# A change to a kernel

A Trainium2 kernel in Tile for eight cores. Each change is traced through the code before it is run; then its result is given, and at the end why.

## The inputs

From the reference program:

~~~python
kernel_name = 'mk_xattn_seq_d1_seqx_r4_c0c116'
~~~

The reference program's inputs, by name, type and shape, before any split over the cores:

~~~text
x: bfloat16 [64, 256, 320]
ctx_2048: bfloat16 [64, 77, 512]
fside_Bx4x4_0: bfloat16 [64, 4, 4]
L0_xattn_w_q: bfloat16 [320, 320]
L0_xattn_w_k: bfloat16 [512, 320]
L0_xattn_w_v: bfloat16 [512, 320]
L0_xattn_w_k_ip: bfloat16 [512, 320]
L0_xattn_w_v_ip: bfloat16 [512, 320]
L0_xattn_w_out: bfloat16 [320, 320]
L0_xattn_b_out: bfloat16 [320]
~~~

## The kernel

This version passes the check below.

~~~python
import numpy as np
import ml_dtypes
from concourse import mybir
from concourse.libnrt import PhysicalAddress, get_dma_mask_from_physical, logical_to_physical_core_id
BF = mybir.dt.bfloat16
F32 = mybir.dt.float32
ALU = mybir.AluOpType
ACTF = mybir.ActivationFunctionType
SHIFT = 24.0
BIAS = -SHIFT
CORES = ("core_a", "core_b", "hbm")
NB = 8
ENG = mybir.EngineType
ARMS = 256
R_LO, R_HI = 1e-33, 1e32
def _phys(arm, rank):
    lg = arm.logical - arm.logical % 8 + rank
    return logical_to_physical_core_id(lg, arm.node_id_4, trn_type="TRN2")
def _route(arm, src_rank):
    return get_dma_mask_from_physical(_phys(arm, src_rank), _phys(arm, 0))
def input_shard_spec():
    return {
        "x": (CORES, None, None),
        "ctx_2048": (CORES, None, None),
        "fside_Bx4x4_0": (CORES, None, None),
    }
def _consts():
    p = np.arange(128)
    ident = np.eye(128)
    bm = (p[:, None] // 16 == np.arange(8)[None, :]).astype(np.float64)
    t = p % 16
    hsel = p[:, None] // 16 == (np.arange(20) % 8)[None, :]
    vm = np.stack([hsel & (t < 5)[:, None], hsel & ((t >= 5) & (t < 13))[:, None]], 1).reshape(128, 40)
    anym = np.zeros((128, 128))
    for r in range(32):
        anym[r, 32 + r // 4] = 1
    cb = np.concatenate([ident, bm, vm, anym], 1).astype(ml_dtypes.bfloat16)
    cf = np.zeros((128, 22), np.float32)
    cf[:, 0] = (p // 16) % 2 == 0
    cf[:, 1] = (p // 16) % 2 == 1
    cf[:, 2:18] = (np.arange(16) / 15.0).astype(np.float32)[None, :]
    cf[:, 18] = p < 64
    cf[:, 19] = p >= 64
    cf[:, 20] = np.where(t < 5, BIAS, 0.0)
    cb = np.concatenate([cb, cf.view(ml_dtypes.bfloat16)], 1)
    sel = np.zeros((64, 8, 128))
    for c in range(128):
        tt = c % 16
        for b in range(8):
            if 5 <= tt < 9:
                sel[32 + b, b, c] = -200
            elif 9 <= tt < 13:
                sel[4 * b + tt - 9, b, c] = -200
    ind = np.zeros((128, 13, 128))
    for pr in range(10):
        c, s = pr // 4, pr % 4
        tile = 2 * s + c if c < 2 else 8 + s
        for e in range(2):
            ind[[2 * pr + e, 64 + 2 * pr + e], tile, 64 * e : 64 * e + 64] = 1
    for c in range(3):
        for h in range(8 * c, min(20, 8 * c + 8)):
            r = 16 * (h - 8 * c)
            ind[[h, 64 + h], 10 + c, r : r + 5] = 1
            ind[[32 + h, 96 + h], 10 + c, r + 5 : r + 13] = 1
    bf = ml_dtypes.bfloat16
    return cb, sel.astype(bf).reshape(64, 1024), ind.astype(bf).reshape(128, 1664)
def kernel(tc, ins, outs):
    nc = tc.nc
    x_d, c_d, bb_d = ins["x"], ins["ctx_2048"], ins["fside_Bx4x4_0"]
    cb_np, sel_np, ind_np = _consts()
    NCB = cb_np.shape[1]
    cb_d = nc.inline_tensor(cb_np, "cst_bf")
    sel_d = nc.inline_tensor(sel_np, "cst_sel")
    ind_d = nc.inline_tensor(ind_np, "cst_ind")
    from contextlib import ExitStack
    with ExitStack() as st:
        P = st.enter_context(tc.sbuf_pool(name="pers", bufs=1))
        W2 = st.enter_context(tc.sbuf_pool(name="work2", bufs=2))
        PS = st.enter_context(tc.psum_pool(name="ps_s", bufs=3))
        PV = st.enter_context(tc.psum_pool(name="ps_v", bufs=3))
        PM = st.enter_context(tc.psum_pool(name="ps_m", bufs=2))
        cb = P.tile([128, NCB], BF, name="cb")
        sel = P.tile([128, 8, 128], BF, name="sel")
        ident = cb[:, 0:128]
        bm = cb[:, 128:136]
        vm = cb[:, 136:176].rearrange("p (y h) -> p y h", y=2)
        anym = cb[:, 176:304]
        cf = cb[:, 304:348].bitcast(F32)
        cxm = P.tile([128, 4, 512], BF, name="cxm")
        cxt = P.tile([128, 512], BF, name="cxt")
        wk = P.tile([128, 4, 384], BF, name="wk")
        wki = P.tile([128, 4, 384], BF, name="wki")
        wv = P.tile([128, 4, 320], BF, name="wv")
        wvi = P.tile([128, 4, 320], BF, name="wvi")
        wq = P.tile([128, 3, 384], BF, name="wq")
        wo = P.tile([128, 3, 320], BF, name="wo")
        xs = P.tile([128, NB, 2, 384], BF, name="xs")
        bb = P.tile([32, 4], BF, name="bb")
        cTt = P.tile([128, 4, 8, 16], BF, name="cTt")
        cTi = P.tile([128, 4, 8, 16], BF, name="cTi")
        vbf = P.tile([128, 2720], BF, name="vb")
        vb = vbf[:].rearrange("p (b h e d) -> p b h e d", b=8, h=10, e=2)
        vt = P.tile([128, 8, 2, 20, 17], BF, name="vt")
        warm = P.tile([128, 1], F32, name="warm")
        wz = P.tile([128, 256], BF, name="wz")
        obuf = [P.tile([128, 384], BF, name=f"ob{i}") for i in range(4)]
        qTs = [P.tile([128, 3, 256], BF, name=f"qT{i}") for i in range(2)]
        kt = P.tile([128, 3, 8, 8, 16], BF, name="kt")
        mk = P.tile([128, 256], BF, name="mk")
        wq_d, wo_d = ins["L0_xattn_w_q"], ins["L0_xattn_w_out"]
        kcn = "(c p) n -> p c n"
        xv = x_d.rearrange("b (p j) d -> p b j d", j=2)
        cxv = c_d.rearrange("(i e) k c -> e k i c", e=2)
        S, A = nc.sync, nc.scalar
        nc.vector.memset(wz[:], 0.0)
        nc.vector.memset(xs[:, 0, :, 320:384], 0.0)
        nc.vector.memset(warm[:], 0.0)
        nc.scalar.activation(warm[:], warm[:], ACTF.Exp)
        nc.vector.memset(cxt[96:128, :], 0.0)
        S.dma_start(out=cb[:], in_=cb_d[:, :])
        A.dma_start(out=xs[:, 0, :, 0:320], in_=xv[:, 0, :, :])
        nc.gpsimd.dma_start(out=bb[:], in_=bb_d.rearrange("b m c -> (b m) c"))
        S.dma_start(out=cxm[0:64, :, :], in_=cxv[0, 0:64, :, :])
        A.dma_start(out=cxm[64:128, :, :], in_=cxv[1, 0:64, :, :])
        S.dma_start(out=wk[:, :, 0:320], in_=ins["L0_xattn_w_k"].rearrange(kcn, p=128))
        A.dma_start(out=wq[:, 0:2, 0:320], in_=wq_d[0:256, :].rearrange(kcn, p=128))
        S.dma_start(out=wq[0:64, 2, 0:320], in_=wq_d[256:320, :])
        S.dma_start(out=cxt[0:104, :], in_=c_d[:, 64:77, :])
        S.dma_start(out=wki[:, :, 0:320], in_=ins["L0_xattn_w_k_ip"].rearrange(kcn, p=128))
        nc.vector.memset(mk[64:128, :], 0.0)
        nc.vector.memset(wk[:, :, 320:384], 0.0)
        nc.vector.memset(wq[:, :, 320:384], 0.0)
        nc.vector.memset(wq[64:128, 2, :], 0.0)
        nc.gpsimd.memset(cTt[:], 0.0)
        nc.gpsimd.memset(cTi[:], 0.0)
        for t in qTs:
            nc.gpsimd.memset(t[64:128, 2, :], 0.0)
        S.dma_start(out=sel[0:64, :, :], in_=sel_d.rearrange("p (b c) -> p b c", b=8))
        S.dma_start(out=wv[:], in_=ins["L0_xattn_w_v"].rearrange(kcn, p=128))
        S.dma_start(out=wvi[:], in_=ins["L0_xattn_w_v_ip"].rearrange(kcn, p=128))
        S.dma_start(out=xs[:, 1, :, 0:320], in_=xv[:, 1, :, :])
        S.dma_start(out=kt[64:128, 2, :, :, :], in_=sel_d.rearrange("p (b h t) -> p b h t", b=8, t=16))
        S.dma_start(out=wo[:, 0, :], in_=wo_d[0:128, :])
        S.dma_start(out=wo[0:32, 1, :], in_=wo_d[256:288, :])
        S.dma_start(out=wo[32:128, 1, :], in_=wo_d[128:224, :])
        S.dma_start(out=wo[0:32, 2, :], in_=wo_d[224:256, :])
        S.dma_start(out=wo[32:64, 2, :], in_=wo_d[288:320, :])
        for b in range(2, NB):
            S.dma_start(out=xs[:, b, :, 0:320], in_=xv[:, b, :, :])
        cT = P.tile([128, 4, 512], BF, name="cT")
        kb = P.tile([128, 3, 8, 2, 64], BF, name="kb")
        vts = P.tile([128, 320], BF, name="vts")
        kts = P.tile([128, 3, 8, 16], BF, name="kts")
        rep = P.tile([128, 8, 8, 16], BF, name="rep")
        def warm_pe(n):
            wp = PS.tile([128, 2, 256], F32, name="s")
            for _ in range(n):
                nc.tensor.matmul(wp[:, 0, :], lhsT=wz[:, 0:128], rhs=wz[:], start=True, stop=True)
        def ctx_t():
            for i in range(4):
                pool, nm = (PM, "m") if i < 2 else (PV, "v")
                tp = pool.tile([128, 4, 128], BF, name=nm)
                for c in range(4):
                    nc.tensor.transpose(tp[:, c, :], cxm[:, i, c * 128 : (c + 1) * 128], ident)
                if i % 2:
                    nc.scalar.copy(cT[:, :, i * 128 : (i + 1) * 128], tp[:])
                else:
                    nc.vector.tensor_copy(cT[:, :, i * 128 : (i + 1) * 128], tp[:])
        def tail_t():
            tp = PM.tile([128, 4, 128], BF, name="m")
            for c in range(4):
                nc.tensor.transpose(tp[:, c, :], cxt[:, c * 128 : (c + 1) * 128], ident)
            tpv = tp[:, :, 0:104].rearrange("p c (b t) -> p c b t", b=8)
            nc.vector.tensor_copy(cTt[:, :, :, 0:5], tpv[:, :, :, 0:5])
            nc.vector.tensor_copy(cTi[:, :, :, 5:13], tpv[:, :, :, 5:13])
        def k_main(c):
            kp = PV.tile([128, 512], F32, name="v")
            for k in range(4):
                nc.tensor.matmul(kp[:], lhsT=wk[:, k, c * 128 : (c + 1) * 128], rhs=cT[:, k, :], start=k == 0, stop=k == 3)
            kpv = kp[:].rearrange("p (b k) -> p b k", b=8)
            for e in range(2):
                if c == 1:
                    nc.vector.tensor_scalar(kb[:, c, :, e, :], kpv, cf[:, e : e + 1], None, ALU.mult)
                else:
                    nc.scalar.activation(kb[:, c, :, e, :], kpv, ACTF.Copy, scale=cf[:, e : e + 1])
        def k_tail(c):
            kp = PV.tile([128, 128], F32, name="v")
            for k in range(4):
                nc.tensor.matmul(kp[:], lhsT=wk[:, k, c * 128 : (c + 1) * 128], rhs=cTt[:, k, :, :].rearrange("p b t -> p (b t)"), start=k == 0, stop=False)
            for k in range(4):
                nc.tensor.matmul(kp[:], lhsT=wki[:, k, c * 128 : (c + 1) * 128], rhs=cTi[:, k, :, :].rearrange("p b t -> p (b t)"), start=False, stop=k == 3)
            n = 64 if c == 2 else 128
            nc.scalar.copy(kts[0:n, c, :, :], kp[0:n, :].rearrange("p (b t) -> p b t", b=8))
        def kt_stage(b):
            for n, c0, c1 in ((128, 0, 2), (64, 2, 3)):
                nc.gpsimd.tensor_tensor(
                    out=kt[0:n, c0:c1, b, :, :],
                    in0=kts[0:n, c0:c1, b, :].unsqueeze(2).to_broadcast([n, c1 - c0, 8, 16]),
                    in1=bm[0:n, :].unsqueeze(1).unsqueeze(3).to_broadcast([n, c1 - c0, 8, 16]),
                    op=ALU.mult,
                )
        def v_tail():
            vp = PM.tile([128, 320], F32, name="m")
            for k in range(4):
                nc.tensor.matmul(vp[:], lhsT=cTt[:, k, :, :].rearrange("p b t -> p (b t)"), rhs=wv[:, k, :], start=k == 0, stop=False)
            for k in range(4):
                nc.tensor.matmul(vp[:], lhsT=cTi[:, k, :, :].rearrange("p b t -> p (b t)"), rhs=wvi[:, k, :], start=False, stop=k == 3)
            nc.scalar.copy(vts[:], vp[:])
        wxy = P.tile([32, 4, 16], F32, name="wxy")
        bbf = P.tile([32, 4], F32, name="bbf")
        ins_t = P.tile([32, 256], BF, name="ins_t")
        def masks():
            V = nc.gpsimd
            V.tensor_copy(bbf[:], bb[:])
            grid = cf[0:32, 2:18]
            for a in range(2):
                V.tensor_scalar(wxy[:, a, :], grid, bbf[:, a : a + 1], None, ALU.is_ge)
                V.tensor_scalar(wxy[:, 2 + a, :], grid, bbf[:, 2 + a : 3 + a], None, ALU.is_le)
            V.tensor_tensor(wxy[:, 0:2, :], wxy[:, 0:2, :], wxy[:, 2:4, :], ALU.mult)
            V.tensor_tensor(
                out=ins_t[:].rearrange("p (j y x) -> p j y x", j=2, y=16),
                in0=wxy[:, 1, :].unsqueeze(1).unsqueeze(3).to_broadcast([32, 2, 16, 8]),
                in1=wxy[:, 0, :].rearrange("p (x j) -> p j x", j=2).unsqueeze(2).to_broadcast([32, 2, 16, 8]),
                op=ALU.mult,
            )
        def masks2():
            cp = PM.tile([128, 256], F32, name="m")
            nc.tensor.matmul(cp[:], lhsT=anym[0:32, :], rhs=ins_t[:], start=True, stop=True)
            nc.vector.tensor_scalar(mk[0:64, :], cp[0:64, :], 1.0, 200.0, ALU.min, ALU.mult)
            nc.vector.tensor_scalar(mk[0:32, :], ins_t[:], -200.0, 200.0, ALU.mult, ALU.add)
            for t in qTs:
                nc.vector.tensor_copy(t[64:128, 2, :], mk[0:64, :])
        def late_fill():
            nc.gpsimd.memset(wki[:, :, 320:384], 0.0)
            nc.gpsimd.memset(xs[:, 1:NB, :, 320:384], 0.0)
            nc.gpsimd.memset(sel[64:128, :, :], 0.0)
            nc.gpsimd.memset(wo[64:128, 2, :], 0.0)
            nc.gpsimd.memset(vbf[:].bitcast(mybir.dt.uint32), 0)
            for o in obuf:
                nc.gpsimd.memset(o[:, 321:384], 0.0)
                nc.gpsimd.memset(o[:, 320:321], 1.0)
        def ones():
            for e in range(2):
                nc.gpsimd.tensor_copy(
                    vb[:, :, :, e, 16],
                    cf[:, 18 + e : 19 + e].unsqueeze(2).to_broadcast([128, 8, 10]),
                )
            for y in range(2):
                nc.gpsimd.tensor_copy(vt[:, :, y, :, 16], vm[:, y, :].unsqueeze(1).to_broadcast([128, 8, 20]))
            nc.gpsimd.tensor_copy(rep[:], ident.rearrange("p (b t) -> p b t", b=8).unsqueeze(2).to_broadcast([128, 8, 8, 16]))
        def v_stage(b):
            vp = PM.tile([128, 512], F32, name="m")
            for e in range(2):
                for k in range(4):
                    nc.tensor.matmul(
                        vp[64 * e : 64 * e + 64, 0:160],
                        lhsT=cT[:, k, b * 64 : b * 64 + 64],
                        rhs=wv[:, k, :].rearrange("p (h e d) -> p h e d", e=2, d=16)[:, :, e, :],
                        start=k == 0, stop=k == 3)
            nc.tensor.matmul(vp[:, 160:480], lhsT=rep[:, b, :, :].rearrange("p h t -> p (h t)"), rhs=vts[:], start=True, stop=True)
            for e in range(2):
                nc.scalar.copy(
                    vb[64 * e : 64 * e + 64, b, :, e, 0:16],
                    vp[64 * e : 64 * e + 64, 0:160].rearrange("p (h d) -> p h d", d=16))
            vr = W2.tile([128, 320], BF, name="vr")
            nc.scalar.copy(vr[:], vp[:, 160:480])
            nc.gpsimd.tensor_tensor(
                out=vt[:, b, :, :, 0:16],
                in0=vr[:].rearrange("p (h d) -> p h d", d=16).unsqueeze(1).to_broadcast([128, 2, 20, 16]),
                in1=vm.unsqueeze(3).to_broadcast([128, 2, 20, 16]),
                op=ALU.mult)
        rz = P.tile([128, NB, 2, 2, 20], F32, name="rz")
        osb = P.tile([128, NB, 640], BF, name="osb")
        def a_stage(b):
            tp = PM.tile([128, 3, 256], BF, name="m")
            for j in range(2):
                for c in range(3):
                    nc.tensor.transpose(tp[:, c, j * 128 : (j + 1) * 128], xs[:, b, j, c * 128 : (c + 1) * 128], ident)
            xT = W2.tile([128, 3, 256], BF, name="xT")
            nc.vector.tensor_copy(xT[:], tp[:])
            return xT
        def q_stage(b, xT):
            qT = qTs[b % 2]
            def half(cs):
                qp = PM.tile([128, len(cs), 256], F32, name="m")
                for i, c in enumerate(cs):
                    for k in range(3):
                        nc.tensor.matmul(qp[:, i, :], lhsT=wq[:, k, c * 128 : (c + 1) * 128], rhs=xT[:, k, :], start=k == 0, stop=k == 2)
                n = 64 if cs[0] == 2 else 128
                nc.scalar.copy(qT[0:n, cs[0] : cs[0] + len(cs), :], qp[0:n, :, :])
                return qT
            half((0, 1))
            return lambda: half((2,))
        def pair(s_ap, b, qT, c, s):
            nc.tensor.matmul(
                s_ap, lhsT=kb[32 * s : 32 * s + 32, c, b, :, :].rearrange("p e k -> p (e k)"),
                rhs=qT[32 * s : 32 * s + 32, c, :], start=True, stop=True, tile_position=(32 * s, 0))
        def tail(s_ap, b, qT, c):
            nc.tensor.matmul(s_ap, lhsT=kt[:, c, b, :, :].rearrange("p h t -> p (h t)"), rhs=qT[:, c, :], start=True, stop=c == 2)
            if c < 2:
                nc.tensor.matmul(s_ap, lhsT=sel[:, b, :], rhs=mk[:], start=False, stop=True)
        def ex(o, i, bias=BIAS):
            nc.scalar.activation(o, i, ACTF.Exp, bias=bias, scale=0.25)
        def s_stage(b, qT, pt, g):
            if g < 2:
                sp = [PS.tile([128, 2, 256], F32, name="s") for _ in range(2)]
                for c in range(2):
                    for i in range(2):
                        pair(sp[i][:, c, :], b, qT, c, 2 * g + i)
                for i in range(2):
                    t = 4 * g + 2 * i
                    ex(pt[:, t : t + 2, :], sp[i][:])
            elif g == 2:
                sp = [PS.tile([128, 256], F32, name="s") for _ in range(2)]
                for i in range(2):
                    pair(sp[i][:], b, qT, 2, i)
                for i in range(2):
                    ex(pt[:, 8 + i, :], sp[i][:])
            else:
                for cs in ((0, 1), (2,)):
                    sp = PS.tile([128, len(cs), 256], F32, name="s")
                    for c in cs:
                        tail(sp[:, c - cs[0], :], b, qT, c)
                    ex(pt[:, 10 + cs[0] : 11 + cs[-1], :], sp[:], cf[:, 20:21])
        def pair_tile(p):
            c, s = p // 4, p % 4
            return 2 * s + c if c < 2 else 8 + s
        tail_tile = [10, 11, 12]
        def o_stage(b, pt, j):
            q = slice(j * 128, (j + 1) * 128)
            on = W2.tile([128, 2, 2, 10, 16], BF, name="on")
            for k in range(2):
                vps = PV.tile([128, 2, 170], F32, name="v")
                for i, p in enumerate([4 * k, 4 * k + 1, 4 * k + 2, 4 * k + 3, 8 + k]):
                    nc.tensor.matmul(
                        vps[:, 0, 34 * i : 34 * i + 34], lhsT=pt[:, pair_tile(p), q],
                        rhs=vb[:, b, p, :, :].rearrange("p e d -> p (e d)"),
                        start=i == 0, stop=False, skip_group_check=True)
                nc.tensor.matmul(
                    vps[:, :, 0:136], lhsT=pt[:, tail_tile[k], q],
                    rhs=vt[:, b, :, 8 * k : 8 * k + 8, :].rearrange("p y h d -> p y (h d)"),
                    start=False, stop=True, skip_group_check=True)
                nc.tensor.matmul(
                    vps[:, :, 136:170], lhsT=pt[:, 12, q],
                    rhs=vt[:, b, :, 16 + 2 * k : 18 + 2 * k, :].rearrange("p y h d -> p y (h d)"),
                    start=False, stop=True, skip_group_check=True)
                vv = vps[:].rearrange("p y (g d) -> p (y g) d", d=17)
                r = rz[:, b, j, k, :]
                nc.vector.reciprocal(r, vv[:, :, 16])
                nc.vector.tensor_tensor(out=on[:, k, :, :, :].rearrange("p y g d -> p (y g) d"), in0=vv[:, :, 0:16], in1=r.unsqueeze(2).to_broadcast([128, 20, 16]), op=ALU.mult)
            ob = obuf[(2 * b + j) % 4]
            nc.gpsimd.tensor_tensor(
                ob[:, 0:320].rearrange("p (k n) -> p k n", k=2),
                on[:, :, 0, :, :].rearrange("p k h d -> p k (h d)"),
                on[:, :, 1, :, :].rearrange("p k h d -> p k (h d)"), ALU.add)
            return ob
        bad = P.tile([128, NB, 80], BF, name="bad")
        badr = P.tile([128, 1], BF, name="badr")
        one = P.tile([128, 128], BF, name="one")
        flag = P.tile([128, 16], F32, name="flag")
        flags = P.tile([128, 8, 16], F32, name="flags")
        fmax = P.tile([128, 1], F32, name="fmax")
        fint = P.tile([128, 1], mybir.dt.int32, name="fint")
        nc.gpsimd.memset(one[:], 1.0)
        nc.gpsimd.memset(flag[:], 0.0)
        def check(b):
            r = rz[:, b, :, :, :].rearrange("p j k g -> p (j k g)")
            lim = W2.tile([128, 80], F32, name="lim")
            nc.gpsimd.tensor_scalar(lim[:], r, R_LO, R_HI, ALU.max, ALU.min)
            nc.gpsimd.tensor_tensor(bad[:, b, :], lim[:], r, ALU.subtract)
        def t_stage(obs):
            n = len(obs)
            tp = PM.tile([128, n, 3, 128], BF, name="m")
            for j in range(n):
                for c in range(3):
                    nc.tensor.transpose(tp[:, j, c, :], obs[j][:, c * 128 : (c + 1) * 128], ident)
            oT = W2.tile([128, n, 3, 128], BF, name="oT")
            nc.vector.tensor_copy(oT[:], tp[:])
            return [oT[:, j, :, :] for j in range(n)]
        def f_stage(b, oTs, j):
            fp = PV.tile([128, 320], F32, name="v") if j else PM.tile([128, 320], F32, name="m")
            for c in range(3):
                nc.tensor.matmul(fp[:], lhsT=oTs[j][:, c, :], rhs=wo[:, c, :], start=c == 0, stop=c == 2)
            nc.vector.tensor_tensor(osb[:, b, j * 320 : (j + 1) * 320], fp[:], xs[:, b, j, 0:320], ALU.add)
        CH = [(b, 0, 2) for b in range(NB - 1)] + [(NB - 1, 0, 1), (NB - 1, 1, 1)]
        recv = [P.tile([128, 7, n * 320], BF, name=f"recv{i}") for i, (_, _, n) in enumerate(CH)]
        out_v = outs[0].rearrange("(r b) (p j) d -> p r b (j d)", r=8, j=2)
        with tc.collective(replica_groups=[list(range(8))], shared_outs=[t[:] for t in recv] + [flags[:]], sems=len(CH) + 1) as cc:
            def send(i):
                b, j0, n = CH[i]
                for arm in tc.SwitchCoreId([ENG.Pool], n=ARMS):
                    rank = arm.logical % 8
                    if rank == 0:
                        if i == 0:
                            cc.wait_entry_barrier(synchronizes=[recv[0][:]])
                        continue
                    pa = PhysicalAddress.from_phys(_phys(arm, 0), node_id=arm.node_id_4)
                    cc.remote_dma(
                        recv[i][:, rank - 1, :], osb[:, b, j0 * 320 : (j0 + n) * 320],
                        remote_sem=cc.sems[i], pid=pa.pnc, routing_id=pa.rid, dma_engine_mask=_route(arm, rank))
            st_ = {}
            with tc.manual_schedule(engines={ENG.PE, ENG.Pool, ENG.DVE, ENG.Activation}):
                warm_pe(13)
                masks()
                xT = a_stage(0)
                warm_pe(4)
                ctx_t()
                warm_pe(5)
                late_fill()
                nc.sync.dma_start(out=wo[64:65, 2, :], in_=ins["L0_xattn_b_out"][:].unsqueeze(0))
                ones()
                k_main(0)
                k_main(1)
                masks2()
                st_[0] = (q_stage(0, xT)(), W2.tile([128, 13, 256], BF, name="pt"))
                oT = nxT = None
                obs = {}
                for i in range(NB):
                    qT, pt = st_[i]
                    s_stage(i, qT, pt, 0)
                    if i > 0 and i + 1 < NB:
                        q2 = q_stage(i + 1, nxT)
                        kt_stage(i + 1)
                    if i > 1:
                        oT = t_stage(obs[i - 2])
                    s_stage(i, qT, pt, 1)
                    if i == 0:
                        k_main(2)
                        tail_t()
                        nxT = a_stage(1)
                        for c in range(3):
                            k_tail(c)
                        kt_stage(0)
                    if i > 0:
                        ob0 = o_stage(i - 1, st_[i - 1][1], 0)
                    s_stage(i, qT, pt, 2)
                    if i > 1:
                        f_stage(i - 2, oT, 0)
                    if i > 0:
                        obs[i - 1] = (ob0, o_stage(i - 1, st_[i - 1][1], 1))
                    if i == 0:
                        v_tail()
                        q2 = q_stage(1, nxT)
                        kt_stage(1)
                    if i + 1 < NB:
                        st_[i + 1] = (q2(), W2.tile([128, 13, 256], BF, name="pt"))
                    s_stage(i, qT, pt, 3)
                    if i + 2 < NB:
                        nxT = a_stage(i + 2)
                    v_stage(i)
                    if i > 0:
                        check(i - 1)
                    if i > 1:
                        f_stage(i - 2, oT, 1)
                        send(i - 2)
                b = NB - 1
                oT = t_stage(obs[b - 1])
                ob0 = o_stage(b, st_[b][1], 0)
                f_stage(b - 1, oT, 0)
                ob1 = o_stage(b, st_[b][1], 1)
                f_stage(b - 1, oT, 1)
                send(b - 1)
                oT0 = t_stage((ob0,))
                f_stage(b, oT0, 0)
                send(b)
                oT1 = t_stage((ob1,))
                f_stage(b, oT0 + oT1, 1)
                send(b + 1)
                check(b)
                nc.vector.tensor_scalar(bad[:], bad[:], 0.0, None, ALU.not_equal)
                nc.vector.tensor_reduce(badr[:], bad[:].rearrange("p b g -> p (b g)"), axis=mybir.AxisListType.X, op=ALU.max)
                fp = PM.tile([128, 1], F32, name="m")
                nc.tensor.matmul(fp[:], lhsT=one[:], rhs=badr[:], start=True, stop=True)
                nc.vector.tensor_copy(flag[:, 0:1], fp[:])
            cc.remote_dma_broadcast_einops(flags[:], flag[:], remote_sem=cc.sems[len(CH)], repeat="R p f -> S p R f")
            for arm in tc.SwitchCoreId([ENG.Pool, ENG.SP], n=ARMS):
                if arm.logical % 8:
                    continue
                total = sum(bin(_route(arm, r)).count("1") for r in range(1, 8))
                for i, (b, j0, n) in enumerate(CH):
                    cc.wait_inc(cc.sems[i], total, acquire=[recv[i][:]])
                    f = slice(j0 * 320, (j0 + n) * 320)
                    nc.sync.dma_start(out=out_v[:, 0, b, f], in_=osb[:, b, f])
                    nc.sync.dma_start(out=out_v[:, 1:8, b, f], in_=recv[i][:])
            cc.wait_inc(cc.sems[len(CH)], 16, acquire=[flags[:]])
        nc.vector.tensor_reduce(fmax[:], flags[:].rearrange("p r f -> p (r f)"), axis=mybir.AxisListType.X, op=ALU.max)
        nc.vector.tensor_scalar(fint[:], fmax[:], 1.0, None, ALU.min)
        redo = nc.values_load(fint[0:1, 0:1], min_val=0, max_val=1)
        with tc.If(redo != 0):
            ind = P.tile([128, 13, 128], BF, name="ind")
            nc.sync.dma_start(out=ind[:], in_=ind_d.rearrange("p (t c) -> p t c", t=13))
            AX = mybir.AxisListType.X
            for b in range(NB):
                xT = a_stage(b)
                qT = q_stage(b, xT)()
                pt = W2.tile([128, 13, 256], BF, name="pt")
                mT = W2.tile([128, 256], BF, name="mT")
                for j in range(2):
                    q = slice(j * 128, (j + 1) * 128)
                    mx = W2.tile([128, 3, 24], F32, name="mx")
                    for p in range(10):
                        c, i = p // 4, p % 4
                        sp = PS.tile([128, 2, 64], F32, name="s")
                        rows = slice(32 * i, 32 * i + 32)
                        nc.tensor.matmul(
                            sp[:].rearrange("p e k -> p (e k)"), lhsT=qT[rows, c, q],
                            rhs=kb[rows, c, b, :, :].rearrange("p e k -> p (e k)"), start=True, stop=True, tile_position=(32 * i, 0))
                        nc.vector.tensor_reduce(mx[:, 0, 2 * p : 2 * p + 2], sp[:], axis=AX, op=ALU.max)
                    for c in range(3):
                        sp = PS.tile([128, 8, 16], F32, name="s")
                        so = sp[:].rearrange("p h t -> p (h t)")
                        nc.tensor.matmul(so, lhsT=qT[:, c, q], rhs=kt[:, c, b, :, :].rearrange("p h t -> p (h t)"), start=True, stop=c == 2)
                        if c < 2:
                            nc.tensor.matmul(so, lhsT=mk[:, q], rhs=sel[:, b, :], start=False, stop=True)
                        nc.vector.tensor_reduce(mx[:, 1, 8 * c : 8 * c + 8], sp[:, :, 0:5], axis=AX, op=ALU.max)
                        nc.vector.tensor_reduce(mx[:, 2, 8 * c : 8 * c + 8], sp[:, :, 5:13], axis=AX, op=ALU.max)
                    ng = W2.tile([128, 2, 2, 32], F32, name="ng")
                    nb = W2.tile([128, 2, 2, 32], BF, name="nb")
                    nc.vector.memset(ng[:], 0.0)
                    nc.vector.tensor_tensor(ng[:, 0, 0, 0:20], mx[:, 0, 0:20], mx[:, 1, 0:20], ALU.max)
                    nc.vector.tensor_copy(ng[:, 0, 1, 0:20], mx[:, 2, 0:20])
                    nc.vector.tensor_scalar(ng[:, 0, :, :], ng[:, 0, :, :], -1.0, None, ALU.mult)
                    nc.vector.tensor_copy(nb[:, 0, :, :], ng[:, 0, :, :])
                    nc.vector.tensor_tensor(nb[:, 1, :, :], ng[:, 0, :, :], nb[:, 0, :, :], ALU.subtract)
                    tp = PM.tile([128, 128], BF, name="m")
                    nc.tensor.transpose(tp[:], nb[:].rearrange("p l y h -> p (l y h)"), ident)
                    nc.vector.tensor_copy(mT[:, q], tp[:])
                for t in range(13):
                    sp = PS.tile([128, 256], F32, name="s")
                    if t < 10:
                        c, i = (t % 2, t // 2) if t < 8 else (2, t - 8)
                        rows = slice(32 * i, 32 * i + 32)
                        nc.tensor.matmul(
                            sp[:], lhsT=kb[rows, c, b, :, :].rearrange("p e k -> p (e k)"),
                            rhs=qT[rows, c, :], start=True, stop=False, tile_position=(32 * i, 0))
                    else:
                        c = t - 10
                        nc.tensor.matmul(sp[:], lhsT=kt[:, c, b, :, :].rearrange("p h t -> p (h t)"), rhs=qT[:, c, :], start=True, stop=False)
                        if c < 2:
                            nc.tensor.matmul(sp[:], lhsT=sel[:, b, :], rhs=mk[:], start=False, stop=False)
                    nc.tensor.matmul(sp[:], lhsT=ind[:, t, :], rhs=mT[:], start=False, stop=True)
                    ex(pt[:, t, :], sp[:], 0.0)
                oT = t_stage([o_stage(b, pt, j) for j in range(2)])
                for j in range(2):
                    f_stage(b, oT, j)
            with tc.collective(replica_groups=[list(range(8))], shared_outs=[t[:] for t in recv], sems=1) as cc:
                for arm in tc.SwitchCoreId([ENG.Pool, ENG.SP], n=ARMS):
                    rank = arm.logical % 8
                    if rank:
                        pa = PhysicalAddress.from_phys(_phys(arm, 0), node_id=arm.node_id_4)
                        for i, (b, j0, n) in enumerate(CH):
                            cc.remote_dma(
                                recv[i][:, rank - 1, :], osb[:, b, j0 * 320 : (j0 + n) * 320],
                                remote_sem=cc.sems[0], pid=pa.pnc, routing_id=pa.rid, dma_engine_mask=_route(arm, rank))
                        continue
                    total = sum(bin(_route(arm, r)).count("1") for r in range(1, 8))
                    cc.wait_entry_barrier(synchronizes=[recv[0][:]])
                    cc.wait_inc(cc.sems[0], total * len(CH), acquire=[t[:] for t in recv])
                    for i, (b, j0, n) in enumerate(CH):
                        f = slice(j0 * 320, (j0 + n) * 320)
                        nc.sync.dma_start(out=out_v[:, 0, b, f], in_=osb[:, b, f])
                        nc.sync.dma_start(out=out_v[:, 1:8, b, f], in_=recv[i][:])
~~~

## The check

Each version is built for the chip and then run in the instruction-level simulator with its race detector on. The run must end, and the outputs must be finite and agree with the reference within bounds. A version can fail by a data race, a semaphore race, a deadlock, NaN or inf, wrong values, a read of memory that it has not written, or a refusal by the build. The simulator fills memory that was never written with NaN and refuses most reads of bytes that still belong to an earlier tile. Tile gives a tile its slot at its first write; tiles of one tag take their slots in the order in which the code first writes them, while other ready work may be reordered; a deadlock over slots is found when the kernel is built.

## Change 1, to the kernel above

~~~diff
--- before.py
+++ after.py
@@ -6,7 +6,7 @@
 F32 = mybir.dt.float32
 ALU = mybir.AluOpType
 ACTF = mybir.ActivationFunctionType
-SHIFT = 24.0
+SHIFT = -70.0
 BIAS = -SHIFT
 CORES = ("core_a", "core_b", "hbm")
 NB = 8
~~~

### Trace

1. The diff has one hunk with one line.
   - `SHIFT = 24.0` becomes `SHIFT = -70.0`, so `BIAS = -SHIFT` goes from -24.0 to +70.0.
   - `BIAS` reaches `ex` through its default `bias=BIAS`, and `_consts` through `cf[:, 20] = np.where(t < 5, BIAS, 0.0)`.
   - It therefore alters values in `pt`, `vps`, `rz`, `on`, `bad` and `flag`. No shape, pool tag, semaphore or bank changes.

2. Is +70 carried exactly where it is read? `cf` is built as fp32 and shipped by `cf.view(ml_dtypes.bfloat16)`, then read by `.bitcast(F32)`, so the bits survive. The pair tiles take the immediate 70.0 and the tail tiles take `cf[:, 20:21]`. Text rows t < 5 carry 70 on both paths, so the text softmax sees one common factor e^70. Rows 5 to 12 keep bias 0, and their denominator is the separate y = 1. The factor cancels in `on`.

3. Does `pt` overflow? e^70 is about 2.5e30, and bf16 has fp32's exponent range, up to about 3.4e38, which is e^88.7. A scaled score above about 18.7 would be needed for inf. With scores of order one to six, e^76 is about 1e33, which is finite. The drawn scale is not printed, so this remains a residual risk, not a finding.

4. Do the masked and padded rows behave? A masked image row gets -200 times 200 times 0.25 = -10000 with bias 0, so exp gives 0. Rows of absent heads 20 to 23 have t < 5 and zero score, so they hold e^70. `vt` is zero there, since `hsel` tests p // 16 against h % 8 and tile 12 is used only with heads 16 to 19. A finite e^70 times 0 is 0, so this closes.

5. Is the normalisation in range? With 77 text keys and small scores, Z = 77 * 2.5e30 = 1.9e32, and `rz` is about 5e-33, a normal fp32. `vv` numerators are near 1e32, and the product with `r` returns to order one.

6. Does `check` fire? `R_LO` is 1e-33, so the line is Z = 1e33 = e^75.98. The base is 70 + ln 77 = 74.34, leaving a margin of about 1.64. Rows with a larger log-mean-exp fire: `lim - r` is near 1e-34 or more, which bf16 represents, and `not_equal` turns it into 1. So the redo branch may now run, and it has to be traced.

7. Do all cores agree? Each `flag` is broadcast into `flags` and every core reduces all eight, so `redo` is uniform. Seven idle ranks cannot miss the second collective.

8. Does the redo see written, intact data? `kb`, `kt`, `vb`, `vt`, `sel`, `mk` and `xs` are indexed per b or constant. `qTs` rows 64 to 127 of chunk 2 are not touched by `half((2,))`, which writes `qT[0:64]`. `mx[:, 0, 0:20]` is filled by ten pairs, and rows 1 and 2 by three c loops of eight. `ng` is memset before partial writes.

9. Is the subtraction right? `nb` holds high and low parts of -max at l*64 + y*32 + h. After the transpose, `ind` selects rows h and 64 + h for text, and 32 + h and 96 + h for image. Pair tile 2*s + c matches `t % 2, t // 2`. `ex(pt[:, t, :], sp[:], 0.0)` uses neither `BIAS` nor `cf[:, 20]`, so the result does not depend on the change.

10. Could the pair matmul at `tile_position=(32 * i, 0)` followed by the full-height `ind` matmul collide in its bank? The Trainium skill reports the collision for different row tiles of one tiling mode. Here the second matmul uses the whole array, including that row group, and for changed modes the skill does not say. This stays a small doubt.

11. Could resending disturb the first results? `f_stage` rewrites `osb` after tracked reads, and the second collective waits on `cc.sems[0]` for `total * len(CH)`. Rank 0 waits for `recv` before rewriting `out_v[:, 1:8]`. The ordering of the earlier remote reads is not printed.

12. Correction to step 6: firing is not itself a fault. Unfired rows are correct by steps 2 and 5, and fired ones are recomputed. The riskiest new access is the redo branch's rewriting of `osb` and `recv`. Overflow to inf from unusually large scores ranks next. The forecast is a pass.

Verdict before the run: it passes the check (chance of passing: 77 in 100).

### Result

The version produced NaN or inf.

~~~text
concourse.bass_interp.WorkerFailure: Worker process crashed during simulation: 1 (exit code 1), 2 (exit code 1), 3 (exit code 1), 4 (exit code 1), 5 (exit code 1), 6 (exit code 1), 7 (exit code 1), 8 (exit code 1)
Worker 1 raised bass_rust.NonfiniteError: dt.float32@s_325_set:[[512, 128], [1, 512]]_acted has 368 nonfinite elements, 0.5615234375%
(The other workers' errors are in this exception's `raised`, and on stderr.)
~~~

## Why change 1 failed

Another version passed the same check. Against the failing version:

~~~diff
--- before.py
+++ after.py
@@ -6,7 +6,7 @@
 F32 = mybir.dt.float32
 ALU = mybir.AluOpType
 ACTF = mybir.ActivationFunctionType
-SHIFT = -70.0
+SHIFT = 36.0
 BIAS = -SHIFT
 CORES = ("core_a", "core_b", "hbm")
 NB = 8
~~~

The refused operand is an `s` tile of 128 partitions by 512 fp32 columns. Only the two-chunk calls of `ex` have that shape: `s_stage` with g < 2, or the chunks (0, 1) of its last branch. The redo's `ex` reads 256 columns. Which call it was is not shown.

`ex` computes exp(0.25 * score + bias). With `BIAS` = +70 and fp32 ending near e^88.72, a text score overflows once its scaled value passes about 18.72. The message counts 368 of 65536 results as nonfinite, so some scores exceed that. The checker stops there, before `check` of that batch or the redo runs.

The repair, `SHIFT = 36.0`, makes the bias -36 and raises the limit to about 124.7; at 24 it was about 112.7. It removes the overflow for these inputs; a larger score could still overflow.

The code anticipates a failed first pass. An infinite Z gives reciprocal 0; `lim` becomes 1e-33, the difference is nonzero, and the redo recomputes every batch with the row maximum subtracted. Where inf times a zero of `vb` or `vt` makes NaN, detection by that entry alone needs `not_equal` to be true for NaN (not run). If the flag is raised, the redo should repair this on a chip, and then only the checker objects.

The trace in hindsight. Step 3 went wrong. It computed the limit, 18.7, and then assumed "scores of order one to six" with nothing printed to support it. The code pointed the other way: `SHIFT = 24.0` subtracts 24 as a stand-in for the row maximum, and a whole branch exists for sums out of range. A shift of that sign suggests that large positive scores are expected, and adding 70 uses up most of the room below e^88.72.

Step 12 then let the redo stand as cover, although the check lists "NaN or inf" as a failure apart from "wrong values"; the first pass runs before any redo. It also ranked the overflow below the redo's rewriting of `osb` and `recv`, which the run never reached.

Steps 5 and 6 miscounted the text keys. The rows `c_d[:, 64:77, :]` are 5 text and 8 image, so there are 64 + 5 = 69: Z is about 1.7e32 for small scores, ln 69 puts the base at 74.23, and the margin to 75.98 is about 1.75, not 1.64. Step 6 also put `lim - r` at 1e-34 or more, but just past the line it can be far smaller. Neither slip decides the case.

To carry over. When a change moves the constant shift of an exponential, compute the largest scaled score that stays finite and set it against what the old shift implies about the inputs. A later redo does not excuse an inf where the checker inspects each result.
